# A change to a kernel

A Trainium2 kernel in raw Bass. Each change is traced through the code before it is run; then its result is given, and at the end why.

## The inputs

From the reference program:

~~~python
kernel_name = 'mk_xattn_seq_d2_seqx_r8_a2e3fc'
~~~

The reference program's inputs, by name, type and shape:

~~~text
x: float32 [4, 256, 256]
ctx_2048: float32 [4, 64, 256]
mask_Bx1xSxS2_ff0: float32 [4, 1, 256, 64]
L0_xattn_Wq: float32 [256, 256]
L0_xattn_bq: float32 [256]
L0_xattn_Wk: float32 [256, 64]
L0_xattn_bk: float32 [64]
L0_xattn_Wv: float32 [256, 64]
L0_xattn_bv: float32 [64]
L0_xattn_Wo: float32 [256, 256]
L0_xattn_bo: float32 [256]
L0_xattn_gamma: float32 [256]
L0_xattn_beta: float32 [256]
L1_xattn_ln1_scale: float32 [256]
L1_xattn_ln1_offset: float32 [256]
L1_xattn_wq1: float32 [256, 2048]
L1_xattn_bq1: float32 [2048]
L1_xattn_wk1: float32 [256, 2048]
L1_xattn_bk1: float32 [2048]
L1_xattn_wv1: float32 [256, 2048]
L1_xattn_bv1: float32 [2048]
L1_xattn_wo1: float32 [2048, 256]
L1_xattn_bo1: float32 [256]
L1_xattn_bias_k1: float32 [1, 1, 16, 128]
L1_xattn_bias_v1: float32 [1, 1, 16, 128]
L1_xattn_ln2_scale: float32 [256]
L1_xattn_ln2_offset: float32 [256]
L1_xattn_wq2: float32 [256, 2048]
L1_xattn_bq2: float32 [2048]
L1_xattn_wk2: float32 [256, 2048]
L1_xattn_bk2: float32 [2048]
L1_xattn_wv2: float32 [256, 2048]
L1_xattn_bv2: float32 [2048]
L1_xattn_wo2: float32 [2048, 256]
L1_xattn_bo2: float32 [256]
L1_xattn_bias_k2: float32 [1, 1, 16, 128]
L1_xattn_bias_v2: float32 [1, 1, 16, 128]
L1_xattn_ln_mlp_scale: float32 [256]
L1_xattn_ln_mlp_offset: float32 [256]
L1_xattn_w_fc1: float32 [256, 1024]
L1_xattn_b_fc1: float32 [1024]
L1_xattn_w_fc2: float32 [1024, 256]
L1_xattn_b_fc2: float32 [256]
~~~

## The kernel

This version passes the check below. Parts that the changes do not touch are left out, as marked.

~~~python
from contextlib import ExitStack
import concourse.bass as bass
from concourse import mybir
F32, F32R = mybir.dt.float32, mybir.dt.float32r
ALU = mybir.AluOpType
ACT = mybir.ActivationFunctionType
AX_X = mybir.AxisListType.X
P = 128
B, S, S2, D = 4, 256, 64, 256
DC = D // P
TILES = B * S // P
NH, KVH, HD = 32, 8, 8
G = NH // KVH
ROWS = 64
RT = P // ROWS
HT = ROWS // HD
NHC = P // HD
VO = HD + 1
CT = 32
LAYERS, H, K = 2, 16, 128
HP = H // 2
KEYS = S2 + 1
CK = B * S2
SLOTS = 4
F = 1024
FC = F // P
HALF = 4
W_K, W_QT, W_V, W_O, W_BV = 0, D, 2 * D, 3 * D, 4 * D
W_COL = W_BV + H
W_N = W_COL + 4
W_MAT = W_BV
HEAD_COLS = H + 4
C_BK, C_BQ, C_BIAS_K, C_BV = (H + j for j in range(4))
FIRST_COLS = 4
C_K, C_V = 0, 1
EPS0, EPS1 = 1e-6, 1e-5
SCALE0, SCALE1 = HD ** -0.5, K ** -0.5
N_FILLS = 8
WARM_UPS = 12
def some(n):
    return not (isinstance(n, int) and n <= 0)
def ln_of1(n):
    return TILES + n - 2
BATCHES = ((0, 2), (0, HALF), (HALF, HALF))
BATCH_END = (2, 2 + HALF, 2 + 2 * HALF)
def build(nc, x_tok, xT_d, ctxT_d, mask_d, w0_d, cols0_d, rows_d, heads_d, bo_d, ln_d, fc1_d, bfc1_d, fc2_d,
          blockmask_d, ident_d, out_d):
    with ExitStack() as ctx:
        place = {}
        def sb(name, shape, dtype=F32):
            place[name] = -(-nc.sbuf_base // 32) * 32
            return ctx.enter_context(nc.sbuf_tensor(name, shape, dtype))
        def over(name, shape, where, skip=0, dtype=F32R):
            return nc.alloc_sbuf_tensor_at(name, shape, dtype, offset=place[where] + 4 * skip)
        def pb(name, shape):
            return ctx.enter_context(nc.psum_tensor(name, shape, F32))
        def sem(name):
            return ctx.enter_context(nc.semaphore(name))
# ... lines 59 to 62 left out
        X = sb("X", [P, TILES, D])
# ... lines 64 to 73 left out
        mask = sb("mask", [P, TILES, S2])
# ... lines 75 to 82 left out
        kblk = sb("kblk", [P, DC, HT, S2])
        vblk = sb("vblk", [P, B, KVH, CT])
        qT0 = sb("qT0", [P, DC, S])
# ... lines 86 to 101 left out
        AC = sb("AC", [P, DC + 1, B, H, S2])
        VW = sb("VW", [P, B, HP, D])
# ... lines 104 to 125 left out
        gTh, gTl = over("gTh", [P, FC, HALF * P], "scores_sb"), over("gTl", [P, FC, HALF * P], "AC")
        GELUS = 4
        gelu = over("gelu", [P, GELUS, HALF * P], "AC", FC * HALF * P, F32)
        s_banks = pb("s_banks", [P, 4, 512])
        bank4 = pb("bank4", [P, 512])
        bank5 = pb("bank5", [P, 512])
        bank6 = pb("bank6", [P, 512])
        bank7 = pb("bank7", [P, 512])
        s0_ps = s_banks[:, 0:RT, :]
        pT0_ps = s_banks[:, 2, :]
        q0_ps = [s_banks[:, 3, c * S:(c + 1) * S] for c in range(DC)]
        vo0_ps = s_banks[:, 2, :]
        o0_ps = bank7[:, :]
        oT0_ps = bank7[:, 0:D]
        wo0_ps = bank7[:, D:2 * D]
        v0_ps = bank5[:, 0:B * KVH * HD]
        first_q0_ps = [s_banks[:, 3, 0:S], bank7[:, 0:S]]
        first_hT_ps = [s_banks[:, 3, i * D:(i + 1) * D] for i in range(2)]
        kT_bank = [bank4[:, :], s_banks[:, 2, :]]
        vT_bank = [bank5[:, :], s_banks[:, 3, :]]
        ac_bank = [[bank6[:, :], bank6[:, :]], [s_banks[:, 0, :], s_banks[:, 1, :]]]
        vw_bank = [[bank6[:, :], bank6[:, :]], [bank5[:, :], bank7[:, :]]]
        bqk_bank = [s_banks[:, 3, :], bank4[:, :]]
        out_bias_ps = s_banks[:, 2, 0:D]
        def kT_ps(layer, w):
            return kT_bank[layer][:, w % 2 * CK:w % 2 * CK + CK]
        def vT_ps(layer, w):
            return vT_bank[layer][:, w % 2 * CK:w % 2 * CK + CK]
        def ac_ps(layer, w):
            return ac_bank[layer][w % 2].rearrange("p (c t) -> p c t", c=DC)
        def vw_ps(layer, w):
            return vw_bank[layer][w % 2].rearrange("p (b d) -> p b d", b=2)
        def bqk_ps(layer, w):
            return bqk_bank[layer][:, w % 2 * CK:w % 2 * CK + CK]
# ... lines 160 to 176 left out
        s0_mm, sc0_done, mx0_done, sub0_done, exp0_done = (
            sem(n) for n in ("s0_mm", "sc0_done", "mx0_done", "sub0_done", "exp0_done"))
# ... lines 179 to 187 left out
        def bias_v_at(h, layer):
            return hcols_flat[:, bass.ds(h * (HEAD_COLS + 1) - layer * H, 1)]
        kT_mm, kT_out, vT_mm, vT_out, ac_mm, ac_out, bqk_mm, bqk_out = (
            sem(n) for n in ("kT_mm", "kT_out", "vT_mm", "vT_out", "ac_mm", "ac_out", "bqk_mm", "bqk_out"))
# ... lines 192 to 207 left out
        def fc_quarter(q):
            if q < DC:
                return fc1l[:, q], fc1[:, q], fc1h[:, q]
            at = slice((q - DC) * FC // 2, (q - DC + 1) * FC // 2)
            return fc2l[:, at], fc2[:, at], fc2h[:, at]
        block = ctx.enter_context(nc.Block())
        ROUNDS = LAYERS * H // SLOTS
        HEADS0 = H
        @block.sync
        def _(sp):
            sp.dma_start(ctxT[:], ctxT_d).then_inc(ctx_in, 16)
            sp.dma_start(w0[:], w0_d).then_inc(w0_in, 16)
            sp.dma_start(ring[0][:], heads_d[0, :, 0:W_MAT]).then_inc(w_in[0], 16)
            sp.dma_start(mask[:], mask_d).then_inc(mask_in, 16)
            sp.dma_start(ident[:], ident_d).then_inc(ident_in, 16)
            sp.dma_start(rows[:, 4 * D:], rows_d[0:1, 4 * D:].to_broadcast([P, KVH * HD])).then_inc(bv_in, 16)
            sp.dma_start(ring[1][:], heads_d[1, :, 0:W_MAT]).then_inc(w_in[1], 16)
            sp.dma_start(ring[2][:], heads_d[2, :, 0:W_MAT]).then_inc(w_in[2], 16)
# ... lines 226 to 234 left out
            for layer in range(LAYERS):
                sp.dma_start(bo_rows[:, layer, :], bo_d[layer:layer + 1, :].to_broadcast([P, D])).then_inc(bo_in, 16)
            sp.dma_start(hcols[:, H:, :], heads_d[H:, :, W_BV:].rearrange("h p c -> p h c")).then_inc(hcols2_in, 16)
            with sp.Fori(1, ROUNDS) as r:
# ... lines 239 to 252 left out
        def _(pool):
# ... lines 254 to 256 left out
            pool.memset(eps1[:], EPS1).then_inc(fills, 1)
            pool.memset(vblk[:], 0.0).then_inc(fills, 1)
            pool.memset(sx[:, :, S2:KEYS], 0.0).then_inc(fills, 1)
            pool.wait_ge(fills, 6)
            pool.memset(vblk[0:S2, :, :, 2 * HD:2 * HD + 1], 1.0).then_inc(fills, 1)
            pool.wait_ge(fills, 7)
            pool.memset(vblk[S2:P, :, :, 2 * HD + 1:2 * HD + 2], 1.0).then_inc(fills, 1)
            pool.wait_ge(fills, N_FILLS)
            def key_blocks(b):
                pool.wait_ge(s0_mm, 2 * DC * b)
                for c in range(DC):
                    pool.tensor_tensor(
                        kblk[:, c], kT0[:, c, bass.ds(b * S2, S2)].unsqueeze(1).to_broadcast([P, HT, S2]),
                        head_of_row[:, :].unsqueeze(2).to_broadcast([P, HT, S2]), ALU.mult).then_inc(kblk_done, 1)
            def values_of(b):
                if some(b):
                    pool.wait_ge(pv0_mm, 2 * b)
                pool.tensor_tensor(vblk_now[:].rearrange("p k e -> p (k e)"),
                                   vblk[:, bass.ds(b, 1)].rearrange("p a k e -> p (a k e)"),
                                   ones[:, 0:1].to_broadcast([P, KVH * CT]), ALU.mult).then_inc(vblk_now_done, 1)
            def rstd_of(n, eps):
                pool.wait_ge(ln_mv, n + 1)
                pool.tensor_tensor(ve[:], mv[:, 1:2], eps, ALU.add).then_inc(ln_eps, 1)
                pool.wait_ge(ln_eps, n + 1)
                pool.tensor_tensor(rstd[:], ve[:], expo[:], ALU.pow).then_inc(ln_rstd, 1)
            def batch_rstd(k):
                n = BATCHES[k][1]
                pool.wait_ge(m_mv, BATCH_END[k])
                pool.tensor_tensor(ve4[:, 0:n], mv4[:, 0:n, 1:2].rearrange("p j a -> p (j a)"),
                                   eps1[:].to_broadcast([P, n]), ALU.add).then_inc(m_eps, 1)
                pool.wait_ge(m_eps, k + 1)
                pool.tensor_tensor(rstd4[:, 0:n], ve4[:, 0:n], expo[:].to_broadcast([P, n]), ALU.pow)\
                    .then_inc(m_rstd, 1)
            def x_plus_bo(i):
                at = X[:, bass.ds(i, 1), :].rearrange("p a d -> p (a d)")
                pool.tensor_tensor(at, at, rows[:, 0:D], ALU.add).then_inc(xbo_done, 1)
            def gamma_beta(i):
                pool.wait_ge(ln_done, i + 1)
                pool.tensor_tensor(z1[:], z0[:], rows[:, D:2 * D], ALU.mult).then_inc(z1_done, 1)
                pool.wait_ge(z1_done, i + 1)
                pool.tensor_tensor(pool_carrier[:], ones[:, 0:1], ones[:, 0:1], ALU.mult)
                pool.tensor_tensor(X[:, bass.ds(i, 1), :].rearrange("p a d -> p (a d)"), z1[:], rows[:, 2 * D:3 * D],
                                   ALU.add).then_inc(x1_done, 1)
            def head_columns(k, w):
                if not (isinstance(k, int) and k < 2):
                    pool.wait_ge(bqk_mm, k - 1)
                pool.tensor_tensor(bq_now[:, w:w + 2].unsqueeze(2), hcols[:, bass.ds(2 * k, 2), C_BQ:C_BQ + 1],
                                   ones[:, 0:2].unsqueeze(2), ALU.mult).then_inc(headcols, 1)
            def pair0(b, first=False, last=False):
                for p in range(2):
# ... lines 307 to 325 left out
            def x_plus_bias(n, layer):
                pool.wait_ge(ln_done, ln_of1(n) + 1)
                at = X[:, bass.ds(n - layer * TILES, 1), :].rearrange("p a d -> p (a d)")
                pool.tensor_tensor(at, at, bo_rows[:, layer, :], ALU.add).then_inc(xbias_done, 1)
            def columns_of(first, n, layer):
                at = slice(first, first + n)
                diagonal = first * (HEAD_COLS + 1) - layer * H
                bias_v = hcols_flat[:, diagonal:diagonal + (n - 1) * (HEAD_COLS + 1) + 1:HEAD_COLS + 1]
                def column(j):
                    return hcols[:, at, j:j + 1].rearrange("p h c -> p (h c)")
                pool.tensor_tensor(kv_cols[:, C_K, at], column(C_BK), column(C_BIAS_K), ALU.subtract)                    .then_inc(kv_cols_done, 1)
                pool.tensor_tensor(kv_cols[:, C_V, at], column(C_BV), bias_v, ALU.subtract).then_inc(kv_cols_done, 1)
# ... lines 338 to 377 left out
            def hTm_low(i):
                pool.wait_ge(hTm_hi, i + 1)
                at = slice(i * P, (i + 1) * P)
                pool.tensor_tensor(hTml[:, :, at], hTm[i % 2], hTmh[:, :, at].bitcast(F32), ALU.subtract)\
                    .then_inc(hTm_lo, 1)
            def x_plus_b2(i):
                pool.tensor_tensor(X[:, i, :], X[:, i, :], rows[:, 3 * D:4 * D], ALU.add).then_inc(xb2_done, 1)
            for half in range(TILES // HALF):
                batch_rstd(half + 1)
# ... lines 387 to 395 left out
        def _(act):
# ... lines 397 to 400 left out
            act.dma_start(xT[:, :, 0:S], xT_d[:, :, 0:S]).then_inc(xt0_in, 16)
            act.wait_ge(const_in, 32)
            nc.scalar.mul(bq_s[:], cols0[:, 0:DC], SCALE0).then_inc(bqs_done, 1)
            for c in range(DC):
                act.wait_ge(kT0_mm, c + 1)
                nc.scalar.activation(kT0[:, c], s_banks[:, c, 0:CK], ACT.Identity,
                                     bias=cols0[:, DC + c:DC + c + 1]).then_inc(kT0_out, 1)
            def q_out(b):
                if some(b):
                    act.wait_ge(s0_mm, 2 * DC * b)
                act.wait_ge(q0_mm, DC * b + DC)
                for c in range(DC):
                    nc.scalar.activation(qT0[:, c], q0_ps[c], ACT.Identity, bias=bq_s[:, c:c + 1],
                                         scale=SCALE0).then_inc(q0_out, 1)
            def exp0(i, p, c):
                act.wait_ge(sub0_done, DC * i + c + 1)
                x = sc0[p][:, c * RT * HT * S2:(c + 1) * RT * HT * S2]
                nc.scalar.activation(x, x, ACT.Exp).then_inc(exp0_done, 1)
            def pT0_copy(i, g):
                act.wait_ge(pT0_mm, 4 * i + g + 1)
                if g == 0 and some(i):
                    act.wait_ge(pv0_mm, i)
                nc.scalar.copy(pT0[:, 4 * g:4 * g + 4], pT0_ps.rearrange("p (j t) -> p j t", j=4))\
                    .then_inc(pT0_out, 1)
            def vo0_copy(i):
                act.wait_ge(pv0_mm, i + 1)
                nc.scalar.copy(vo0[:], vo0_ps.rearrange("p (j t) -> p j t", j=4)).then_inc(vo0_out, 1)
            def oT0_copy(i):
                act.wait_ge(oT0_mm, i + 1)
                nc.scalar.copy(oT0[:], oT0_ps.rearrange("p (c t) -> p c t", c=DC)).then_inc(oT0_out, 1)
            def kT_copies(h, w, layer=0):
                act.wait_ge(kT_mm, h + 2)
                for j in range(2):
                    nc.scalar.activation(kT[:, w + j], kT_ps(layer, w + j), ACT.Identity,
                                         bias=kv_cols[:, C_K, bass.ds(h + j, 1)]).then_inc(kT_out, 1)
            def vT_copies(h, w, layer=0):
                act.wait_ge(vT_mm, h + 2)
                for j in range(2):
                    nc.scalar.activation(vT[:, w + j], vT_ps(layer, w + j), ACT.Identity,
                                         bias=kv_cols[:, C_V, bass.ds(h + j, 1)]).then_inc(vT_out, 1)
            def ac_copy(h, hh, w, layer=0):
                act.wait_ge(ac_mm, h + 1)
                nc.scalar.copy(AC[:, 0:DC, :, hh, :].rearrange("p c b a t -> p c b (a t)"),
                               ac_ps(layer, w).rearrange("p c (b t) -> p c b t", b=B)).then_inc(ac_out, 1)
            def bqk_copy(k, hh, layer=0):
                act.wait_ge(bqk_mm, k + 1)
                nc.scalar.copy(AC[:, DC, :, hh, :], bqk_bank[layer].rearrange("p (h b t) -> p b h t", h=2, b=B))\
                    .then_inc(bqk_out, 1)
            def vw_odd(h, hp, w, layer=0):
                act.wait_ge(vw_mm, h + 1)
                rows_to = slice(S2 * (w % 2), S2 * (w % 2) + S2)
                nc.scalar.copy(VW[rows_to, 1::2, hp, :].rearrange("p b a d -> p b (a d)"), vw_ps(layer, w)[S2:P])\
                    .then_inc(vw_odd_out, 1)
            def hT_out_of(ps, n, p, layer):
                at = 4 * layer
                for c in range(DC):
                    nc.scalar.activation(hT[p][:, c], ps[:, c * P:(c + 1) * P], ACT.Identity,
                                         bias=ln_all[:, at + DC + c:at + DC + c + 1],
                                         scale=ln_all[:, at + c:at + c + 1]).then_inc(hT_out, 1)
            def tile0(b, p, first=False, last=False):
                i = 2 * b + p
                w1, w2 = 2 * p, 2 * p + 1
                h1, h2 = SLOTS * b + w1, SLOTS * b + w2
                hp = bass.ds(i, 1)
                next_tile = not (last and p == 1)
                if not (first and p == 0):
                    kT_copies(h1, w1)
                pT0_copy(i, 0)
                vT_copies(h1, w1)
                if not (first and p == 0):
                    oT0_copy(i - 1)
                pT0_copy(i, 1)
                ac_copy(h1, bass.ds(h1, 1), w1)
                pT0_copy(i, 2)
                if next_tile:
                    exp0(i + 1, 1 - p, 0)
                vw_odd(h1, hp, w1)
                pT0_copy(i, 3)
                ac_copy(h2, bass.ds(h2, 1), w2)
                if p == 0 and not last:
                    q_out(b + 1)
                if next_tile:
                    exp0(i + 1, 1 - p, 1)
                else:
                    act.wait_ge(ln_in, 16)
                    act.wait_ge(hT_mm, 2)
                    for n in range(2):
                        hT_out_of(first_hT_ps[n], n, n, 0)
                vo0_copy(i)
                vw_odd(h2, hp, w2)
                bqk_copy(i, bass.ds(h1, 2))
# ... lines 492 to 508 left out
            def hT_copies(n, p, layer):
                act.wait_ge(hT_mm, n + 1)
                act.wait_ge(s_mm, n - 1)
                hT_out_of(hT_ps, n, p, layer)
            def exp1(n):
                act.wait_ge(sub_done, n + 1)
                nc.scalar.activation(px[:], px[:], ACT.Exp, scale=SCALE1).then_inc(exp_done, 1)
            def pT_copies(n):
                for g in range(2):
                    act.wait_ge(pT_mm, 2 * n + g + 1)
                    if g == 0 and some(n):
                        act.wait_ge(o_mm, n)
                    nc.scalar.copy(pT[:, 4 * g:4 * g + 4], pT_ps[g][:, :].rearrange("p (j t) -> p j t", j=4))\
                        .then_inc(pT_out, 1)
            def hTm_copies(i):
                act.wait_ge(hTm_mm, i + 2)
                at = 4 * LAYERS
                for t in range(i, i + 2):
                    if t >= 2:
                        act.wait_ge(hTm_lo, t - 1)
                    for c in range(DC):
                        nc.scalar.activation(hTm[t % 2][:, c], hTm_ps[t][:, c * P:(c + 1) * P],
                                             ACT.Identity, bias=ln_all[:, at + DC + c:at + DC + c + 1],
                                             scale=ln_all[:, at + c:at + c + 1]).then_inc(hTm_out, 1)
                    act.wait_ge(hTm_out, DC * (t + 1))
                    nc.scalar.copy(hTmh[:, :, t * P:(t + 1) * P], hTm[t % 2]).then_inc(hTm_hi, 1)
            def fc_high(q):
                act.wait_ge(mlp_in, 48)
                low, w, high = fc_quarter(q)
                nc.scalar.copy(high, w).then_inc(fc_hi, 1)
# ... lines 539 to 602 left out
        def _(dve):
            dve.wait_ge(w0_in, 16)
            for c in range(DC):
                nc.vector.tensor_copy(
                    wk_rep[:, c].rearrange("p (k g d) -> p k g d", k=KVH, g=G),
                    w0[:, c, D:D + KVH * HD].rearrange("p (k d) -> p k d", k=KVH).unsqueeze(2)
                    .to_broadcast([P, KVH, G, HD])).then_inc(wkrep_done, 1)
            dve.wait_ge(const_in, 32)
            nc.vector.tensor_reduce(head_of_row[:], blockmask[:].rearrange("p (r g) -> p g r", g=HT), AX_X, ALU.add)\
                .then_inc(head_of_row_done, 1)
            dve.wait_ge(head_of_row_done, 1)
            for c in range(DC):
                dve.wait_ge(kT0_out, c + 1)
                nc.vector.tensor_tensor(
                    kblk[:, c], kT0[:, c, 0:S2].unsqueeze(1).to_broadcast([P, HT, S2]),
                    head_of_row[:, :].unsqueeze(2).to_broadcast([P, HT, S2]), ALU.mult).then_inc(kblk_done, 1)
            def tile_of(i):
                return X[:, bass.ds(i, 1), :].rearrange("p a d -> p (a d)")
            def ln_moments(x, n):
                if some(n):
                    dve.wait_ge(ln_done, n)
                nc.vector.bn_stats(stats[:], x).then_inc(ln_stats, 1)
                dve.wait_ge(ln_stats, n + 1)
                nc.vector.tensor_copy(carrier[:], stats[:, 0:1])
                nc.vector.bn_aggr(mv[:], stats[:]).then_inc(ln_mv, 1)
            def ln_normal(out, x, n):
                dve.wait_ge(ln_rstd, n + 1)
                nc.vector.tensor_scalar(out, x, mv[:, 0:1], rstd[:], ALU.subtract, ALU.mult).then_inc(ln_done, 1)
            def batch_moments(k):
                first, n = BATCHES[k]
                done = BATCH_END[k] - n
                if k:
                    dve.wait_ge(m_mv, done)
                for j in range(n):
                    nc.vector.bn_stats(stats4[:, j, :], tile_of(first + j)).then_inc(m_stats, 1)
                if k:
                    dve.wait_ge(m_done, done)
                for j in range(n):
                    dve.wait_ge(m_stats, done + j + 1)
                    nc.vector.bn_aggr(mv4[:, j, :], stats4[:, j, :]).then_inc(m_mv, 1)
            def batch_normal(k):
                first, n = BATCHES[k]
                dve.wait_ge(m_rstd, k + 1)
                for j in range(n):
                    if k == 1:
                        dve.wait_ge(hT_mm, LAYERS * TILES)
                    elif k == 2:
                        dve.wait_ge(hTm_mm, j + 1)
                    nc.vector.tensor_scalar(xn[j][:], tile_of(first + j), mv4[:, j, 0:1], rstd4[:, j:j + 1],
                                            ALU.subtract, ALU.mult).then_inc(m_done, 1)
            dve.wait_ge(mask_in, 16)
            def half0(p, c):
                return sc0[p][:, c * RT * HT * S2:(c + 1) * RT * HT * S2].rearrange("p (h t) -> p h t", t=S2)
            def max_of0(c):
                return mx0[:, c * RT * HT:(c + 1) * RT * HT]
            def masked0(i, p, c):
                if c == 0 and not (isinstance(i, int) and i < 2):
                    dve.wait_ge(pT0_mm, 4 * i - 4)
                dve.wait_ge(s0_mm, DC * i + c + 1)
                nc.vector.tensor_tensor(half0(p, c), s0_ps.rearrange("p r (g t) -> p (r g) t", t=S2),
                                        mask[:, bass.ds(i, 1), :].to_broadcast([P, RT * HT, S2]), ALU.add)\
                    .then_inc(sc0_done, 1)
            def max0(i, p, c):
                dve.wait_ge(sc0_done, DC * i + c + 1)
                nc.vector.tensor_reduce(max_of0(c), half0(p, c), AX_X, ALU.max).then_inc(mx0_done, 1)
            def sub0(i, p, c):
                dve.wait_ge(mx0_done, DC * i + c + 1)
                nc.vector.tensor_tensor(half0(p, c), half0(p, c), max_of0(c).unsqueeze(2)
                                        .to_broadcast([P, RT * HT, S2]), ALU.subtract).then_inc(sub0_done, 1)
            def out0(i, p):
                dve.wait_ge(o0_mm, i + 1)
                o = o0_ps.rearrange("p (j e) -> p j e", e=CT)
                nc.vector.reciprocal(rden0[:].rearrange("p (j a) -> p j a", a=2), o[:, :, 2 * HD:2 * VO])\
                    .then_inc(rden0_done, 1)
                dve.wait_ge(rden0_done, i + 1)
                nc.vector.tensor_tensor(
                    o0[p][:].rearrange("p (j a d) -> p j a d", a=2, d=HD),
                    o[:, :, 0:2 * HD].rearrange("p j (a d) -> p j a d", a=2),
                    rden0[:].rearrange("p (j a) -> p j a", a=2).unsqueeze(3).to_broadcast([P, NH // 2, 2, HD]), ALU.mult)\
                    .then_inc(o0_done, 1)
            def residual0(i):
                dve.wait_ge(wo0_mm, i + 1)
                if some(i):
                    dve.wait_ge(ln_done, i)
                dve.wait_ge(xbo_done, i + 1)
                nc.vector.tensor_tensor(y0[:], wo0_ps, tile_of(i), ALU.add).then_inc(y0_done, 1)
                dve.wait_ge(y0_done, i + 1)
                ln_moments(y0[:], i)
            def normal0(i):
                if some(i):
                    dve.wait_ge(z1_done, i)
                ln_normal(z0[:], y0[:], i)
            def bias_v_add(h, w, layer):
                dve.wait_ge(w_in[w], (h - w) * 4 + 16)
                column = bias_v_at(h, layer)
                if isinstance(h, int) and h % H == 0:
                    if layer:
                        dve.wait_ge(out_bias_mm, layer)
                    nc.vector.tensor_scalar(bias_acc[:], ring[w][:, W_O:], column, None, ALU.mult)                        .then_inc(bias_added, 1)
                else:
                    dve.wait_ge(bias_added, h)
                    nc.vector.scalar_tensor_tensor(bias_acc[:], ring[w][:, W_O:], column, bias_acc[:],
                                                   ALU.mult, ALU.add).then_inc(bias_added, 1)
            def out_bias_of(layer):
                dve.wait_ge(out_bias_mm, layer + 1)
                dve.wait_ge(bo_in, 32)
                nc.vector.tensor_tensor(bo_rows[:, layer, :], bo_rows[:, layer, :], out_bias_ps, ALU.add)\
                    .then_inc(out_bias_done, 1)
            def vw_even(h, hp, w, layer=0):
                dve.wait_ge(vw_mm, h + 1)
                rows_to = slice(S2 * (w % 2), S2 * (w % 2) + S2)
                nc.vector.tensor_copy(VW[rows_to, 0::2, hp, :].rearrange("p b a d -> p b (a d)"),
                                      vw_ps(layer, w)[0:S2]).then_inc(vw_even_out, 1)
            def tile0(b, p, first=False, last=False):
                i = 2 * b + p
                w1, w2 = 2 * p, 2 * p + 1
                h1, h2 = SLOTS * b + w1, SLOTS * b + w2
                hp = bass.ds(i, 1)
                next_tile = not (last and p == 1)
                if not next_tile:
                    dve.wait_ge(x1_done, 2)
                    batch_moments(0)
                if not (first and p == 0):
                    out0(i - 1, 1 - p)
                if next_tile:
                    masked0(i + 1, 1 - p, 0)
                if not (first and p == 0):
                    residual0(i - 1)
                if next_tile:
                    max0(i + 1, 1 - p, 0)
                    sub0(i + 1, 1 - p, 0)
                    masked0(i + 1, 1 - p, 1)
                else:
                    batch_normal(0)
                if not (first and p == 0):
                    normal0(i - 1)
                vw_even(h1, hp, w1)
                if next_tile:
                    max0(i + 1, 1 - p, 1)
                    sub0(i + 1, 1 - p, 1)
                bias_v_add(h1, w1, 0)
                bias_v_add(h2, w2, 0)
                vw_even(h2, hp, w2)
                if not next_tile:
                    out0(i, p)
            dve.wait_ge(fills, N_FILLS)
            dve.wait_ge(bv_in, 16)
            dve.wait_ge(v0_mm, 1)
            v_ps = v0_ps.rearrange("p (b k d) -> p b k d", b=B, k=KVH)
            bv = rows[:, 4 * D:].rearrange("p (k d) -> p k d", k=KVH).unsqueeze(1).to_broadcast([P, B, KVH, HD])
            for half in range(2):
                part = slice(S2 * half, S2 * half + S2)
                nc.vector.tensor_tensor(vblk[part, :, :, HD * half:HD * half + HD], v_ps[part], bv[part], ALU.add)\
                    .then_inc(v0_out, 1)
            for c in range(DC):
                masked0(0, 0, c)
                max0(0, 0, c)
                sub0(0, 0, c)
            dve.wait_ge(hcols0_in, 16)
            tile0(0, 0, first=True)
            tile0(0, 1, first=True)
            dve.wait_ge(hcols1_in, 16)
            with dve.Fori(1, B - 1) as b:
                tile0(b, 0)
                tile0(b, 1)
            tile0(B - 1, 0, last=True)
            tile0(B - 1, 1, last=True)
            def scores_out(n, b):
                dve.wait_ge(s_mm, n + 1)
                nc.vector.tensor_tensor(
                    sx[:, :, 0:S2], sx_ps.rearrange("p r (j t) -> p (r j) t", t=S2),
                    AC[:, DC, bass.ds(b, 1)].rearrange("p a h t -> p (a h) t"), ALU.add).then_inc(sx_done, 1)
                dve.wait_ge(sx_done, n + 1)
                nc.vector.tensor_reduce(mx[:], sx[:], AX_X, ALU.max).then_inc(mx_done, 1)
                dve.wait_ge(mx_done, n + 1)
                nc.vector.tensor_tensor(px[:], sx[:], mx[:].unsqueeze(2).to_broadcast([P, H, KEYS]), ALU.subtract)\
                    .then_inc(sub_done, 1)
            def sums(n):
                dve.wait_ge(exp_done, n + 1)
                nc.vector.tensor_reduce(sm[:], px[:], AX_X, ALU.add).then_inc(sm_done, 1)
                dve.wait_ge(sm_done, n + 1)
                nc.vector.reciprocal(rs[:], sm[:]).then_inc(rs_done, 1)
            def weights(n):
                dve.wait_ge(rs_done, n + 1)
                if some(n):
                    dve.wait_ge(pT_mm, 2 * n)
                nc.vector.tensor_tensor(pm[:], px[:, :, 0:S2], rs[:].unsqueeze(2).to_broadcast([P, H, S2]),
                                        ALU.mult).then_inc(pm_done, 1)
            def divide(h, done):
                nc.vector.tensor_tensor(pm[:, h, :], px[:, h, 0:S2], rs[:, h].unsqueeze(2)
                                        .to_broadcast([P, HP, S2]), ALU.mult).then_inc(done, 1)
            def first_tile(layer):
                n = layer * TILES
                h0, h1 = slice(0, HP), slice(HP, H)
                def add_bqk(h, half, done):
                    nc.vector.tensor_tensor(sx[:, h, 0:S2], sx_ps[:, half].rearrange("p (j t) -> p j t", t=S2),
                                            AC[:, DC, 0, h, :], ALU.add).then_inc(done, 1)
                def maximum(h, done):
                    nc.vector.tensor_reduce(mx[:, h], sx[:, h, :], AX_X, ALU.max).then_inc(done, 1)
                def subtract(h, done):
                    nc.vector.tensor_tensor(px[:, h, :], sx[:, h, :], mx[:, h].unsqueeze(2).to_broadcast([P, HP, KEYS]),
                                            ALU.subtract).then_inc(done, 1)
                def total(h, done):
                    nc.vector.tensor_reduce(sm[:, h], px[:, h, :], AX_X, ALU.add).then_inc(done, 1)
                dve.wait_ge(bqk_out, (layer + 1) * HP)
                dve.wait_ge(half_mm, layer + 1)
# ... lines 809 to 835 left out
                dve.wait_ge(sm_done, n + 1)
                nc.vector.reciprocal(rs[:, h1], sm[:, h1]).then_inc(rs_done, 1)
                dve.wait_ge(rs_done, n + 1)
                divide(h1, pm_done)
            def x_add(n, i):
                dve.wait_ge(o_mm, n + 1)
                dve.wait_ge(xbias_done, n + 1)
                nc.vector.tensor_tensor(tile_of(i), tile_of(i), o_ps, ALU.add).then_inc(x_done, 1)
# ... lines 844 to 887 left out
            def pair1(k, at, w):
                h, hp = 2 * k, bass.ds(at, 1)
                for j in range(2):
                    bias_v_add(h + j, w + j, 1)
                    vw_even(h + j, hp, w + j, 1)
# ... lines 893 to 899 left out
            def gelu_parts(k):
                f = k % FC
                dve.wait_ge(g_out, k + 1)
                if k == FC:
                    dve.wait_ge(y_mm, HALF)
                nc.vector.tensor_copy(gTh[:, f], gelu[:, k % GELUS]).then_inc(g_hi, 1)
                dve.wait_ge(g_hi, k + 1)
                nc.vector.tensor_tensor(gTl[:, f], gelu[:, k % GELUS], gTh[:, f].bitcast(F32), ALU.subtract)\
                    .then_inc(g_lo, 1)
            def y_out(i):
                dve.wait_ge(xb2_done, i + 1)
                dve.wait_ge(y_mm, i + 1)
                nc.vector.tensor_tensor(tile_of(i), tile_of(i), y_ps[i % len(y_ps)], ALU.add).then_inc(y_done, 1)
            gelu_parts(0)
            gelu_parts(1)
# ... lines 915 to 928 left out
        def _(pe):
            def mm(out, lhsT, rhs, k=0, n=1, **kw):
                return nc.tensor.matmul(out, lhsT, rhs, start=(k == 0), stop=(k == n - 1), **kw)
            def mm3(out, lhsT, rhs, k=0, n=1, **kw):
                (ah, al), (bh, bl) = lhsT, rhs
                nc.tensor.matmul(out, ah, bh, start=(k == 0), stop=False, **kw)
                nc.tensor.matmul(out, al, bh, start=False, stop=False, **kw)
                return nc.tensor.matmul(out, ah, bl, start=False, stop=(k == n - 1), **kw)
# ... lines 937 to 946 left out
            def q0(b, i=None):
                ps = q0_ps
                if i is None:
                    pe.wait_ge(xt0_in, 16)
                    ps = first_q0_ps
                else:
                    pe.wait_ge(xt_in, 16)
                    if some(i):
                        pe.wait_ge(bqk_out, i)
                for m in range(DC):
                    for c in range(DC):
                        last = mm(ps[m], w0[:, c, m * P:(m + 1) * P], xT[:, c, bass.ds(b * S, S)], c, DC,
                                  skip_group_check=True)
                    last.then_inc(q0_mm, 1)
            wv = slice(D + KVH * HD, D + 2 * KVH * HD)
            for b in range(B):
                for half in range(2):
                    for c in range(DC):
                        last = mm(v0_ps[S2 * half:S2 * half + S2, b * KVH * HD:(b + 1) * KVH * HD],
                                  ctxT[:, c, b * S2:(b + 1) * S2], w0[:, c, wv], c, DC)
            last.then_inc(v0_mm, 1)
            q0(0)
            def s0(i, p, c):
                if p == 0 and c == 0:
                    pe.wait_ge(q0_out, i + DC)
                    pe.wait_ge(kblk_done, i + DC)
                if isinstance(i, int) and i == 0:
                    pe.wait_ge(kT0_out, DC)
                if some(DC * i + c):
                    pe.wait_ge(sc0_done, DC * i + c)
                for t in range(RT):
                    rows_of = slice(t * ROWS, (t + 1) * ROWS)
                    last = mm(s0_ps[:, t], qT0[rows_of, c, p * P:(p + 1) * P],
                              kblk[rows_of, c].rearrange("p g t -> p (g t)"))
                last.then_inc(s0_mm, 1)
            def turn0(i, p, g):
                if g % 2 == 0:
                    pe.wait_ge(exp0_done, DC * i + g // 2 + 1)
                if some(4 * i + g):
                    pe.wait_ge(pT0_out, 4 * i + g)
                if g == 0 and some(i):
                    pe.wait_ge(vo0_out, i)
                for j in range(4):
                    last = nc.tensor.transpose(pT0_ps[:, j * P:(j + 1) * P],
                                               sc0[p][:, (4 * g + j) * P:(4 * g + j + 1) * P], ident[:])
                last.then_inc(pT0_mm, 1)
            def values0(i, b):
                pe.wait_ge(pT0_out, 4 * i + 4)
                pe.wait_ge(vblk_now_done, b + 1)
                for hp in range(NH // 2):
                    j, at = hp % 4, hp // 4
                    last = mm(vo0_ps[j * CT:(j + 1) * CT, at * P:(at + 1) * P], vblk_now[:, hp * 2 // G, :], pT0[:, hp],
                              skip_group_check=True)
                last.then_inc(pv0_mm, 1)
            def turn_back0(i):
                pe.wait_ge(vo0_out, i + 1)
                if some(i):
                    pe.wait_ge(y0_done, i)
                else:
                    pe.wait_ge(q0_out, DC)
                for j in range(4):
                    last = nc.tensor.transpose(o0_ps[:, j * P:(j + 1) * P], vo0[:, j], ident[:])
                last.then_inc(o0_mm, 1)
            def turn_o0(i, p):
                pe.wait_ge(o0_done, i + 1)
                for c in range(DC):
                    last = nc.tensor.transpose(oT0_ps[:, c * P:(c + 1) * P], o0[p][:, c * P:(c + 1) * P], ident[:])
                last.then_inc(oT0_mm, 1)
            def wo0(i):
                pe.wait_ge(oT0_out, i + 1)
                for c in range(DC):
                    last = mm(wo0_ps, oT0[:, c], w0[:, c, D + 2 * KVH * HD:], c, DC, skip_group_check=True)
                last.then_inc(wo0_mm, 1)
            def keys(h, w, layer=0):
                pe.wait_ge(w_in[w], (h - w) * 4 + 16)
                if some(h):
                    pe.wait_ge(kT_out, h - w % 2)
                for c in range(DC):
                    last = mm(kT_ps(layer, w), ring[w][:, W_K + c * K:W_K + (c + 1) * K], ctxT[:, c], c, DC,
                              skip_group_check=True)
                last.then_inc(kT_mm, 1)
            def vals(h, w, layer=0):
                if some(h):
                    pe.wait_ge(vT_out, h - w % 2)
                for c in range(DC):
                    last = mm(vT_ps(layer, w), ring[w][:, W_V + c * K:W_V + (c + 1) * K], ctxT[:, c], c, DC,
                              skip_group_check=True)
                last.then_inc(vT_mm, 1)
            def ac(h, w, layer=0):
                pe.wait_ge(kT_out, h + 1)
                if layer == 1:
                    pe.wait_ge(ac_out, h - 1)
                elif some(h):
                    pe.wait_ge(vw_even_out, h)
                    pe.wait_ge(vw_odd_out, h)
                for j in range(DC):
                    last = mm(ac_ps(layer, w)[:, j], ring[w][:, W_QT + j * P:W_QT + (j + 1) * P], kT[:, w],
                              skip_group_check=True)
                last.then_inc(ac_mm, 1)
            def bqk(k, h, w, layer=0):
                pe.wait_ge(headcols, k + 1)
                if some(k):
                    pe.wait_ge(bqk_out, k)
                for j in range(2):
                    last = mm(bqk_ps(layer, w + j), bq_now[:, w + j:w + j + 1].to_broadcast([P, P]), kT[:, w + j], skip_group_check=True)
                last.then_inc(bqk_mm, 1)
            def vw(h, w, layer=0):
                pe.wait_ge(vT_out, h + 1)
                if layer == 1:
                    pe.wait_ge(vw_even_out, h - 1)
                    pe.wait_ge(vw_odd_out, h - 1)
                else:
                    pe.wait_ge(ac_out, h + 1)
                for pair_of in range(2):
                    at = slice(pair_of * P, (pair_of + 1) * P)
                    last = mm(vw_ps(layer, w)[:, pair_of], vT[:, w, at], ring[w][:, W_O:], skip_group_check=True)
                last.then_inc(vw_mm, 1)
            def hT_turn(ps, n, p):
                if isinstance(n, int) and n < 2:
                    pe.wait_ge(m_done, n + 1)
                else:
                    pe.wait_ge(ln_done, ln_of1(n) + 1)
                for c in range(DC):
                    last = nc.tensor.transpose(ps[:, c * P:(c + 1) * P], xn[p][:, c * P:(c + 1) * P], ident[:])
                last.then_inc(hT_mm, 1)
            def tile0(b, p, first=False, last=False):
                i = 2 * b + p
                w1, w2 = 2 * p, 2 * p + 1
                h1, h2 = SLOTS * b + w1, SLOTS * b + w2
                next_tile = not (last and p == 1)
                if not (first and p == 0):
                    keys(h1, w1)
                    keys(h2, w2)
                    turn_back0(i - 1)
                turn0(i, p, 0)
                vals(h1, w1)
                vals(h2, w2)
                if not (first and p == 0):
                    turn_o0(i - 1, 1 - p)
                if next_tile:
                    s0(i + 1, 1 - p, 0)
                turn0(i, p, 1)
                if not (first and p == 0):
                    wo0(i - 1)
                ac(h1, w1)
                turn0(i, p, 2)
                if next_tile:
                    s0(i + 1, 1 - p, 1)
                vw(h1, w1)
                turn0(i, p, 3)
                ac(h2, w2)
                if p == 0 and not last:
                    q0(b + 1, i)
                if not next_tile:
                    if some(i):
                        pe.wait_ge(bqk_out, i)
                    for n in range(2):
                        hT_turn(first_hT_ps[n], n, n)
                values0(i, b)
                vw(h2, w2)
                if next_tile:
                    pe.wait_ge(q0_out, DC * (b + 1 if p == 0 and last else b + 2))
                else:
                    pe.wait_ge(hT_out, 2 * DC)
                bqk(i, h1, w1)
            keys(0, 0)
            keys(1, 1)
            for c in range(DC):
                s0(0, 0, c)
            pe.wait_ge(ident_in, 16)
            tile0(0, 0, first=True)
            tile0(0, 1, first=True)
            with pe.Fori(1, B - 1) as b:
                tile0(b, 0)
                tile0(b, 1)
            tile0(B - 1, 0, last=True)
            tile0(B - 1, 1, last=True)
            def hT_turn_ahead(n, p):
                pe.wait_ge(hT_out, DC * n)
                hT_turn(hT_ps, n, p)
            def scores(n, p, b):
                pe.wait_ge(hT_out, DC * n + DC)
                if some(n):
                    pe.wait_ge(sx_done, n)
                for half in range(2):
                    for c in range(DC):
                        last = mm(sx_ps[:, half], hT[p][:, c],
                           AC[:, c, bass.ds(b, 1), half * HP:(half + 1) * HP, :].rearrange("p a h t -> p (a h t)"),
                           c, DC)
                last.then_inc(s_mm, 1)
            def first_scores(layer):
                n = layer * TILES
                pe.wait_ge(hT_out, DC * n + DC)
                if some(n):
                    pe.wait_ge(sx_done, n)
                for half in range(2):
                    for c in range(DC):
                        last = mm(sx_ps[:, half], hT[0][:, c],
                                  AC[:, c, 0, half * HP:(half + 1) * HP, :].rearrange("p h t -> p (h t)"), c, DC)
                    last.then_inc(s_mm if half else half_mm, 1)
            def half_turn(n, g):
                if some(n):
                    pe.wait_ge(pT_out, 2 * n)
                for j in range(4):
                    hp = 4 * g + j
                    last = nc.tensor.transpose(pT_ps[g][:, j * P:(j + 1) * P],
                                               pm[:, 2 * hp:2 * hp + 2, :].rearrange("p h t -> p (h t)"), ident[:])
                last.then_inc(pT_mm, 1)
            def bias_row(layer):
                pe.wait_ge(bias_added, (layer + 1) * H)
                mm(out_bias_ps, ones[:], bias_acc[:]).then_inc(out_bias_mm, 1)
            def weights_turn(n):
                pe.wait_ge(pm_done, n + 1)
                half_turn(n, 0)
                half_turn(n, 1)
            def first_turn_values(n):
                def rest():
                    pe.wait_ge(pm_done, n + 1)
                    half_turn(n, 1)
                    hT_turn_ahead(n + 2, 0)
                pe.wait_ge(half_pm, n // TILES * 2 + 1)
                half_turn(n, 0)
                values(n, 0, halfway=rest)
            def values(n, b, halfway=None):
                if some(n):
                    pe.wait_ge(x_done, n)
                for hp in range(HP):
                    if halfway and hp == HP // 2:
                        halfway()
                    if hp % 4 == 0:
                        pe.wait_ge(pT_out, 2 * n + hp // 4 + 1)
                    last = mm(o_ps, pT[:, hp], VW[:, bass.ds(b, 1), hp, :].rearrange("p a d -> p (a d)"), hp, HP)
                last.then_inc(o_mm, 1)
            def hTm_turn(i):
                if i == 0:
                    pe.wait_ge(hT_out, LAYERS * TILES * DC)
                elif i < 6:
                    pe.wait_ge(hTm_out, DC * i)
                for t in range(i, i + 2):
                    pe.wait_ge(m_done, BATCH_END[0] + t + 1)
                    for c in range(DC):
                        last = nc.tensor.transpose(hTm_ps[t][:, c * P:(c + 1) * P],
                                                   xn[t % HALF][:, c * P:(c + 1) * P], ident[:])
                    last.then_inc(hTm_mm, 1)
            def fc1_product(half, f):
                if f == 0:
                    pe.wait_ge(fc_lo, 4)
                    pe.wait_ge(hTm_lo, (half + 1) * HALF)
                if half or f >= 2:
                    pe.wait_ge(g_out, half * FC + f - 1)
                for c in range(DC):
                    w, t = slice(f * P, (f + 1) * P), slice(half * HALF * P, (half + 1) * HALF * P)
                    last = mm3(g_ps[f % 2], (fc1h[:, c, w], fc1l[:, c, w]), (hTmh[:, c, t], hTml[:, c, t]), c, DC)
                last.then_inc(g_mm, 1)
# ... lines 1201 to 1296 left out
def kernel(**inputs):
# ... lines 1298 to 1301 left out
    def columns(v):
        return v.reshape(-1, P).T
    def rows_by_chunk(w):
        return w.reshape(DC, P, -1).transpose(1, 0, 2)
# ... lines 1306 to 1310 left out
        def get(name):
            return a[f"{p1}{name}{i + 1}"]
# ... lines 1313 to 1343 left out
    for name, value in arrays.items():
        value = np.ascontiguousarray(value)
        feed[f"in_{name}_dram"] = value
        args.append(nc.dram_tensor(f"in_{name}_dram", value.shape, mybir.dt.from_np(value.dtype),
                                   kind="ExternalInput").ap())
    args.append(nc.dram_tensor("out_dram", (P, TILES, D), F32, kind="ExternalOutput").ap())
# ... lines 1350 to 1353 left out
~~~

## The check

Each version is built for the chip and then run in the instruction-level simulator with its race detector on. The run must end, and the outputs must be finite and agree with the reference within bounds. A version can fail by a data race, a semaphore race, a deadlock, NaN or inf, wrong values, a read of memory that it has not written, or a refusal by the build. The simulator fills memory that was never written with NaN and refuses most reads of bytes that still belong to an earlier tile.

## Change 1, to the kernel above

~~~diff
--- before.py
+++ after.py
@@ -11,7 +11,7 @@
 TILES = B * S // P
 NH, KVH, HD = 32, 8, 8
 G = NH // KVH
-ROWS = 64
+ROWS = 32
 RT = P // ROWS
 HT = ROWS // HD
 NHC = P // HD
@@ -132,20 +132,20 @@
         bank6 = pb("bank6", [P, 512])
         bank7 = pb("bank7", [P, 512])
         s0_ps = s_banks[:, 0:RT, :]
-        pT0_ps = s_banks[:, 2, :]
-        q0_ps = [s_banks[:, 3, c * S:(c + 1) * S] for c in range(DC)]
-        vo0_ps = s_banks[:, 2, :]
+        pT0_ps = bank4[:, :]
+        q0_ps = [bank5[:, c * S:(c + 1) * S] for c in range(DC)]
+        vo0_ps = bank4[:, :]
         o0_ps = bank7[:, :]
         oT0_ps = bank7[:, 0:D]
         wo0_ps = bank7[:, D:2 * D]
-        v0_ps = bank5[:, 0:B * KVH * HD]
-        first_q0_ps = [s_banks[:, 3, 0:S], bank7[:, 0:S]]
-        first_hT_ps = [s_banks[:, 3, i * D:(i + 1) * D] for i in range(2)]
-        kT_bank = [bank4[:, :], s_banks[:, 2, :]]
-        vT_bank = [bank5[:, :], s_banks[:, 3, :]]
+        v0_ps = bank6[:, 0:B * KVH * HD]
+        first_q0_ps = [bank5[:, 0:S], bank7[:, 0:S]]
+        first_hT_ps = [bank5[:, i * D:(i + 1) * D] for i in range(2)]
+        kT_bank = [s_banks[:, 2, :], s_banks[:, 2, :]]
+        vT_bank = [s_banks[:, 3, :], s_banks[:, 3, :]]
         ac_bank = [[bank6[:, :], bank6[:, :]], [s_banks[:, 0, :], s_banks[:, 1, :]]]
         vw_bank = [[bank6[:, :], bank6[:, :]], [bank5[:, :], bank7[:, :]]]
-        bqk_bank = [s_banks[:, 3, :], bank4[:, :]]
+        bqk_bank = [bank5[:, :], bank4[:, :]]
         out_bias_ps = s_banks[:, 2, 0:D]
         def kT_ps(layer, w):
             return kT_bank[layer][:, w % 2 * CK:w % 2 * CK + CK]
@@ -263,7 +263,7 @@
             pool.memset(vblk[S2:P, :, :, 2 * HD + 1:2 * HD + 2], 1.0).then_inc(fills, 1)
             pool.wait_ge(fills, N_FILLS)
             def key_blocks(b):
-                pool.wait_ge(s0_mm, 2 * DC * b)
+                pool.wait_ge(s0_mm, 2 * b)
                 for c in range(DC):
                     pool.tensor_tensor(
                         kblk[:, c], kT0[:, c, bass.ds(b * S2, S2)].unsqueeze(1).to_broadcast([P, HT, S2]),
@@ -407,7 +407,7 @@
                                      bias=cols0[:, DC + c:DC + c + 1]).then_inc(kT0_out, 1)
             def q_out(b):
                 if some(b):
-                    act.wait_ge(s0_mm, 2 * DC * b)
+                    act.wait_ge(s0_mm, 2 * b)
                 act.wait_ge(q0_mm, DC * b + DC)
                 for c in range(DC):
                     nc.scalar.activation(qT0[:, c], q0_ps[c], ACT.Identity, bias=bq_s[:, c:c + 1],
@@ -472,9 +472,9 @@
                 pT0_copy(i, 1)
                 ac_copy(h1, bass.ds(h1, 1), w1)
                 pT0_copy(i, 2)
+                vw_odd(h1, hp, w1)
                 if next_tile:
                     exp0(i + 1, 1 - p, 0)
-                vw_odd(h1, hp, w1)
                 pT0_copy(i, 3)
                 ac_copy(h2, bass.ds(h2, 1), w2)
                 if p == 0 and not last:
@@ -658,9 +658,11 @@
             def masked0(i, p, c):
                 if c == 0 and not (isinstance(i, int) and i < 2):
                     dve.wait_ge(pT0_mm, 4 * i - 4)
-                dve.wait_ge(s0_mm, DC * i + c + 1)
-                nc.vector.tensor_tensor(half0(p, c), s0_ps.rearrange("p r (g t) -> p (r g) t", t=S2),
-                                        mask[:, bass.ds(i, 1), :].to_broadcast([P, RT * HT, S2]), ALU.add)\
+                dve.wait_ge(s0_mm, i + 1)
+                nc.vector.tensor_tensor(
+                    half0(p, c).rearrange("p (r g) t -> p r g t", r=RT),
+                    s0_ps[:, :, c * HT * S2:(c + 1) * HT * S2].rearrange("p r (g t) -> p r g t", t=S2),
+                    mask[:, bass.ds(i, 1), :].unsqueeze(1).to_broadcast([P, RT, HT, S2]), ALU.add)\
                     .then_inc(sc0_done, 1)
             def max0(i, p, c):
                 dve.wait_ge(sc0_done, DC * i + c + 1)
@@ -724,19 +726,18 @@
                     batch_moments(0)
                 if not (first and p == 0):
                     out0(i - 1, 1 - p)
-                if next_tile:
-                    masked0(i + 1, 1 - p, 0)
                 if not (first and p == 0):
                     residual0(i - 1)
                 if next_tile:
+                    masked0(i + 1, 1 - p, 0)
+                    masked0(i + 1, 1 - p, 1)
                     max0(i + 1, 1 - p, 0)
                     sub0(i + 1, 1 - p, 0)
-                    masked0(i + 1, 1 - p, 1)
                 else:
                     batch_normal(0)
+                vw_even(h1, hp, w1)
                 if not (first and p == 0):
                     normal0(i - 1)
-                vw_even(h1, hp, w1)
                 if next_tile:
                     max0(i + 1, 1 - p, 1)
                     sub0(i + 1, 1 - p, 1)
@@ -754,10 +755,12 @@
                 part = slice(S2 * half, S2 * half + S2)
                 nc.vector.tensor_tensor(vblk[part, :, :, HD * half:HD * half + HD], v_ps[part], bv[part], ALU.add)\
                     .then_inc(v0_out, 1)
-            for c in range(DC):
-                masked0(0, 0, c)
-                max0(0, 0, c)
-                sub0(0, 0, c)
+            masked0(0, 0, 0)
+            max0(0, 0, 0)
+            sub0(0, 0, 0)
+            masked0(0, 0, 1)
+            max0(0, 0, 1)
+            sub0(0, 0, 1)
             dve.wait_ge(hcols0_in, 16)
             tile0(0, 0, first=True)
             tile0(0, 1, first=True)
@@ -966,18 +969,22 @@
                                   ctxT[:, c, b * S2:(b + 1) * S2], w0[:, c, wv], c, DC)
             last.then_inc(v0_mm, 1)
             q0(0)
-            def s0(i, p, c):
-                if p == 0 and c == 0:
+            def s0(i, p):
+                if p == 0:
                     pe.wait_ge(q0_out, i + DC)
                     pe.wait_ge(kblk_done, i + DC)
-                if isinstance(i, int) and i == 0:
+                if some(i):
+                    pe.wait_ge(sc0_done, DC * i)
+                    pe.wait_ge(kT_out, 2 * i)
+                    pe.wait_ge(vT_out, 2 * i)
+                else:
                     pe.wait_ge(kT0_out, DC)
-                if some(DC * i + c):
-                    pe.wait_ge(sc0_done, DC * i + c)
-                for t in range(RT):
-                    rows_of = slice(t * ROWS, (t + 1) * ROWS)
-                    last = mm(s0_ps[:, t], qT0[rows_of, c, p * P:(p + 1) * P],
-                              kblk[rows_of, c].rearrange("p g t -> p (g t)"))
+                    pe.wait_ge(kT_out, 2)
+                for c in range(DC):
+                    for t in range(RT):
+                        rows_of = slice(t * ROWS, (t + 1) * ROWS)
+                        last = mm(s0_ps[:, t, c * HT * S2:(c + 1) * HT * S2], qT0[rows_of, c, p * P:(p + 1) * P],
+                                  kblk[rows_of, c].rearrange("p g t -> p (g t)"), skip_group_check=True)
                 last.then_inc(s0_mm, 1)
             def turn0(i, p, g):
                 if g % 2 == 0:
@@ -1021,6 +1028,8 @@
                 pe.wait_ge(w_in[w], (h - w) * 4 + 16)
                 if some(h):
                     pe.wait_ge(kT_out, h - w % 2)
+                if layer == 0 and not (isinstance(h, int) and h < 2):
+                    pe.wait_ge(sc0_done, h - w % 2 + DC)
                 for c in range(DC):
                     last = mm(kT_ps(layer, w), ring[w][:, W_K + c * K:W_K + (c + 1) * K], ctxT[:, c], c, DC,
                               skip_group_check=True)
@@ -1083,15 +1092,13 @@
                 vals(h2, w2)
                 if not (first and p == 0):
                     turn_o0(i - 1, 1 - p)
-                if next_tile:
-                    s0(i + 1, 1 - p, 0)
                 turn0(i, p, 1)
                 if not (first and p == 0):
                     wo0(i - 1)
+                if next_tile:
+                    s0(i + 1, 1 - p)
                 ac(h1, w1)
                 turn0(i, p, 2)
-                if next_tile:
-                    s0(i + 1, 1 - p, 1)
                 vw(h1, w1)
                 turn0(i, p, 3)
                 ac(h2, w2)
@@ -1111,8 +1118,7 @@
                 bqk(i, h1, w1)
             keys(0, 0)
             keys(1, 1)
-            for c in range(DC):
-                s0(0, 0, c)
+            s0(0, 0)
             pe.wait_ge(ident_in, 16)
             tile0(0, 0, first=True)
             tile0(0, 1, first=True)
~~~

### Trace

1. Diff, in order.
 - ROWS 64→32 gives RT=4, HT=4. RT*HT stays 16.
 - Bank map: s0_ps becomes banks 0..3. pT0 and vo0 go to bank4; q0, first_hT and layer-0 bqk go to bank5; v0 goes to bank6. Layer-0 kT goes to bank 2 and layer-0 vT to bank 3.
 - Pool key_blocks and ACT q_out wait `s0_mm` at 2*b.
 - ACT tile0: vw_odd moves before exp0(i+1,.,0).
 - DVE masked0: waits `s0_mm` i+1 and uses 4-D patterns.
 - DVE tile0: both masked0 calls come first, after residual0. vw_even moves before normal0.
 - DVE prologue: masked, max, sub for c=0, then the same for c=1.
 - PE s0: one call per tile and one increment, with new waits on kT_out and vT_out. In tile0, s0 sits after wo0.

2. Shapes. kblk becomes [128,2,4,64], so `kblk[rows_of, c]` has 256 columns. Row tile t writes bank t at columns c*256..c*256+255. Sixteen heads per chunk are ordered r*4+g, which is the same global order as before. head_of_row sums blockmask over r and leaves head mod 4, which suits 32-row tiles. The declaration of head_of_row is not printed.

3. Do the row tiles collide in PSUM? Different row tiles may not write one bank at once. Here t selects the bank, so each bank sees one row group only. The second start flag (c=1) clears bits in a bank whose c=0 columns are already complete and never accumulated, and the data stays. No fault.

4. Is the masked0 operand legal? The output, the scores and the mask are each [128,4,4,64], that is three free dimensions. out0 already gives tensor_tensor three free dimensions. Only one input is in PSUM. The read spans four banks, and the Trainium skill (Advanced Engine Details) says trn2 can read several PSUM banks with one instruction. Legal.

5. s0_mm counts. s0(0)→1, s0(1)→2, s0(2)→3. masked0(i) waits i+1. q_out(1) waits 2, and s0(1,1) is issued in PE tile 0, before q0(1). key_blocks(1) waits 2. For b=3, both wait 6, which is s0(0..5). These agree with the last readers of qT0 and kblk.

6. Does s0(0,0) deadlock on `kT_out` 2? PE issues keys(0,0) and keys(1,1) first, so kT_mm reaches 2. ACT's kT_copies(0,0) is absent from the first tile0, so it lies in the omitted lines before it. Its place relative to exp0(0,0,0) is not printed and is not guessed at.

7. s0(1,1) in tile 0: sc0_done≥2, kT_out≥2, vT_out≥2. ACT runs pT0_copy(0,0) and then vT_copies(0,0), fed by PE's turn0(0,0,0) and vals. PE's turn0(0,0,1) waits pT0_out≥1. No cycle. s0(2,0) in tile 1: sc0_done≥4, kT_out≥4, vT_out≥4, q0_out≥4, kblk_done≥4. kT_copies(2,2) and vT_copies(2,2) lead tile 1, and q_out(1) is in tile 0. A middle trip, i=3 issuing s0(4): kT_out≥8 from heads 6 and 7. Satisfied.

8. Do the moved DVE lines cycle? masked0(i+1) stands after residual0(i-1), which needs wo0_mm≥i; PE issues wo0(i-1) before s0(i+1). vw_even(h1) needs vw(h1). PE reaches that through turn0(i,p,2), which waits exp0_done≥2i+2, and exp0(i,.,1) ran in the previous tile. ACT places vw_odd after pT0_copy(i,2), which is fed before vw. No loop.

9. Bank 2 reuse. keys(h≥2) overwrites scores of tile i=h/2. For h=2 and h=3 it waits sc0_done≥4, meaning both masked0 calls of tile 1 are complete. keys(0) and keys(1) precede s0(0,0), and s0 then waits kT_out 2. Closed by `pe.wait_ge(sc0_done, h - w % 2 + DC)`.

10. Bank 3 reuse. vals(h) gained no sc0_done wait. Its only wait is `if some(h): pe.wait_ge(vT_out, h - w % 2)`. For tiles 1..7 it is issued after keys, which has waited sc0_done≥2i+2, so all bank 3 reads are over.

11. The same question for tile 0, where keys is skipped. PE issues s0(0,0), waits ident_in, then runs `turn0(0,0,0)`, whose only live wait is exp0_done≥1; vals(0,0) and vals(1,1) follow. vals(0) has no wait, and vals(1) waits vT_out≥0, which is always true. exp0(0,0,0) needs `sub0_done` 1.

 The DVE prologue runs masked0(0,0,0), max0, sub0(0,0,0) (sub0_done=1), and only then masked0(0,0,1). That last op reads `s0_ps[:, :, 256:512]`, bank 3 included, and raises sc0_done to 2.

12. Could another edge order masked0(0,0,1) before vals(1,1)? From s0(0,0) on, PE's live waits up to that point are q0_out≥2, kblk_done≥2, kT0_out, kT_out≥2, ident_in and exp0_done≥1. None comes from DVE work after sub0(0,0,0). A PE wait that covers it is `sc0_done, DC * i` in s0(1,1), which is issued after vals. So vals(1,1) writes bank 3 columns 256..511 and vals(0,0) writes columns 0..255, while masked0(0,0,1) may be reading columns 256..511. In the version before, vT sat in bank5 and scores in banks 0 and 1, so this pair did not exist. The PSUM page also says TensorE-write against VectorE-read in one bank × quadrant raises a collision, even at disjoint columns.

13. Remaining reuses. v0 in bank6 against ac(0): turn0(0,0,0) waits exp0_done 1, behind the DVE v0 adds in queue order. Bank5: q0(b+1) waits bqk_out≥i, and bqk waits q0_out. Bank4: pT0 and vo0 keep their former waits. Layer-1 banks in attention, pair1 and first_tile are partly unseen.

14. Weighing. No deadlock shows in the printed lines. The values would be right if the timing happened to favour the reader. The unordered pair is in every run's first tile: the vals(0/1) writes to bank 3 against the masked0(0,0,1) read. A detector that goes by ordering should report it early, so a data race is expected.

Verdict before the run: it fails with a data race (chance of passing: 9 in 100).

### Result

The version failed with a data race.

~~~text
PsumBankConflict: PSUM bank conflict (core 0): PE WRITE(s_banks) and the earlier DVE READ(s_banks) both use PSUM bank 3, partitions 0-31, and nothing orders them: the earlier instruction is DVE instruction #11 and engine PE is only synchronized with DVE instructions through #10.
Prior Instruction I-1434 : DVE TensorTensor wait:S[s0_mm]>=1 out=[dt.float32@scores_sb_set+1024:[[4096, 128], [1, 1024]]] in=[dt.float32@s_banks_set+256:[[2048, 128], [512, 4], [1, 256]], dt.float32@mask_set:[[512, 128], [0, 4], [0, 4], [1, 64]]] op=AluOpType.add  update:S[sc0_done]++1
Current Instruction I-2557 :  PE Matmult out=[dt.float32@s_banks_set+1536:[[2048, 128], [1, 256]]] in=[dt.float32@ctxT_set:[[512, 128], [1, 256]], dt.float32@ring0_set+512:[[1024, 128], [1, 128]]] start_tensor_calc=True stop_tensor_calc=False tile_size=(128, 128) tile_position=(0, 0) 
~~~

## Trying a fix

Steps 11 and 12 found it: PE's write at `s_banks` +1536 is `vals(0, 0)`, DVE #11 is `masked0(0, 0, 1)`, and #10 is the `sub0` that PE reaches through `exp0_done`. `vals` must itself wait for `sc0_done` 2, since tile 0 skips `keys`.

~~~diff
--- before.py
+++ after.py
@@ -1036,4 +1036,6 @@
                 last.then_inc(kT_mm, 1)
             def vals(h, w, layer=0):
+                if layer == 0:
+                    pe.wait_ge(sc0_done, h - w % 2 + DC)
                 if some(h):
                     pe.wait_ge(vT_out, h - w % 2)
~~~

Heads 0 and 1 now wait for `sc0_done` 2, so both reads of tile 0's scores finish before bank 3 is written. The DVE needs only `s0_mm` 1 for them, already issued, so no cycle arises. Later heads repeat the count `keys` waited for, and the next increments need a later `s0`. The remaining risk is the handover of banks 4 and 5 to the second layer, partly in left-out lines; a pass is likelier than not. Chance of passing: 80 in 100.

The patched version passed the check.

The run confirms that the wait in `vals` cures the fault; the patched version was not run on a chip. Its only new order is in the first tile, where `vals(0, 0)` can no longer overlap `masked0(0, 0, 1)`; from head 2 on it repeats the wait in `keys`. "must itself wait" is too strong: the wait could also stand before the first `vals` call. The forecast's doubt about banks 4 and 5 rested partly on left-out lines.

## Why change 1 failed

The deciding rule, in the Trainium skill's PSUM page, goes by bank and quadrant: a TensorE write beside a VectorE read collides even at disjoint columns and can give wrong data. Before the change layer-0 vT used `bank5` and the scores banks 0 and 1, so a first `vals` without a wait for `sc0_done` was harmless. A chip is exposed whenever timing makes the two overlap; not run.

The trace in hindsight. Steps 11 and 12 decided it, and the race they found holds. Step 12 named both the disjoint-column write of `vals(0,0)`, which the message reports, and the byte overlap of `vals(1,1)`. The pass of the patched version settles, for the simulator, the doubt in step 6 about the hidden first `kT_copies`, and the layer-1 banks that step 13 left open; both rested on left-out lines. It also bears out the no-cycle findings of steps 7 and 8 and the operand shape in step 4 as far as build and simulator go. The runs showed no second fault.

To carry over. When a buffer moves into a PSUM bank that another engine reads or writes, check the first iteration separately: a wait inherited from a preceding call, here `keys`, is missing where that call is skipped or, as for heads 0 and 1, made earlier without the wait. Two engines' accesses to disjoint columns of one bank still need ordering where they share a quadrant.
